# A change to a kernel

A Trainium2 kernel in raw Bass. Each change is traced through the code before it is run; then its result is given, and at the end why.

## The inputs

From the reference program:

~~~python
kernel_name = 'mk_macaron_d1_jaxref_r4_4d6790'
~~~

The reference program's inputs, by name, type and shape:

~~~text
L0_attn_hidden_states: float32 [8, 512, 512]
L0_attn_w_q: float32 [512, 512]
L0_attn_w_kv: float32 [64, 512]
L0_attn_w_proj: float32 [512, 512]
L0_attn_b_proj: float32 [512]
L0_ffn_w_gate: float32 [512, 2048]
L0_ffn_w_up: float32 [512, 2048]
L0_ffn_w_down: float32 [2048, 512]
~~~

## The kernel

This version passes the check below. Parts that the changes do not touch are left out, as marked.

~~~python
from contextlib import ExitStack
import concourse.bass as bass
from concourse import mybir
F32 = mybir.dt.float32
F32R = mybir.dt.float32r
BF16 = mybir.dt.bfloat16
ALU = mybir.AluOpType
ACT = mybir.ActivationFunctionType
AX = mybir.AxisListType
P = 128
EPS = 1e-5
MASKED = 3.0e38
def macaron_kernel(nc, x_in, w_gu, w_d, w_q, w_kv, w_p, b_p, rotary, out):
    BATCHES, S, D = x_in.shape
    KD = D // P
    NCH, NR = w_gu.shape[0], w_gu.shape[1]
    TT = S // P
    NB = 2
    GROUPS = BATCHES // NB
    STEPS = NCH * NB
    HD = w_kv.shape[2] // 2
    HEADS = D // HD
    HG = P // HD
    NHG = HEADS // HG
# ... lines 25 to 29 left out
    at = [(nc.sbuf_base + 63) // 64 * 64]
    def to_line():
        at[0] = (at[0] + LINE - 1) // LINE * LINE
    def place(name, shape, dt):
        size = 1
        for s in shape[1:]:
            size *= s
        size *= 2 if dt == BF16 else 4
        t = nc.alloc_sbuf_tensor_at(name, shape, dt, offset=at[0])
        at[0] += (size + 31) // 32 * 32
        return t
    halves = place("halves", [P, TT], F32)
    stats = place("stats", [P, NB, TT, 6], F32)
# ... lines 43 to 49 stand in the diff
    ident = place("ident", [P, P], F32)
    x_sb = place("x_sb", [P, 2, NB * TT, D], F32)
    xnt_h = place("xnt_h", [P, NB, KD, S], F32R)
    xnt_l = place("xnt_l", [P, NB, KD, S], F32R)
# ... lines 54 to 73 left out
    at[0] = shared_end
    wq_h = place("wq_h", [P, KD, D], F32R)
    wq_l = place("wq_l", [P, KD, D], F32R)
    wp_h = place("wp_h", [P, KD, D], F32R)
    wp_l = place("wp_l", [P, KD, D], F32R)
    wkv_h = place("wkv_h", [P, KD, 2 * HD], F32R)
    wkv_l = place("wkv_l", [P, KD, 2 * HD], F32R)
    rot = place("rot", [P, TT, 4, HD], F32)
    bias = place("bias", [P, D], F32)
    kvt = place("kvt", [2 * HD, S], F32)
    kvtok = place("kvtok", [P, 2, TT, 2, HD], F32)
    krot = place("krot", [P, 2, TT, HD], F32)
# ... lines 86 to 95 stand in the diff
    att = place("att", [P, D], F32)
    raw_p_at = at[0]
    raw_p = place("raw_p", [P, KD, D], F32)
    at[0] = raw_p_at
# ... lines 100 to 105 left out
    with ExitStack() as ctx:
        def sem(name):
            return ctx.enter_context(nc.semaphore(name))
        def sems(name, n):
            return [sem(f"{name}{i}") for i in range(n)]
        bank = [ctx.enter_context(nc.psum_tensor(f"bank{i}", [P, 512], F32)) for i in range(8)]
# ... lines 112 to 145 left out
        kvt_done = sem("kvt_done")
        kv_turned = sem("kv_turned")
        kvtok_done = sem("kvtok_done")
        k_step = sem("k_step")
# ... lines 150 to 155 stand in the diff
        qt_done = sem("qt_done")
        score_done = sem("score_done")
        masked = sem("masked")
        exp_done = sem("exp_done")
# ... lines 160 to 163 left out
        rsum_done = sem("rsum_done")
        rwide_done = sem("rwide_done")
        r_turned = sem("r_turned")
        rt_done = sem("rt_done")
        att_done = sem("att_done")
        att_h_done = sem("att_h_done")
# ... lines 170 to 178 left out
        def ln_aggregate(v, m, slot):
            v.wait_ge(ln_stat, m * 2 * TT + TT)
            passed(v, passed_vector)
            for t in range(TT):
                v.bn_aggr(meanvar[:, slot, t], stats[:, slot, t]).then_inc(ln_stat, 1)
        def ln_normalise(v, m, slot, t, x):
# ... lines 185 to 188 left out
            v.tensor_scalar(xn[:, t % 2], x, meanvar[:, slot, t, 0:1], rstd[:, slot, t:t + 1],
                            ALU.subtract, ALU.mult).then_inc(xn_done, 1)
        def ln_lo(v, m, slot, t, ps):
            tok = slice(t * P, (t + 1) * P)
            v.wait_ge(xnt_h_done, m * TT + t + 1)
            v.tensor_tensor(xnt_l[:, slot, :, tok], ps[:, :].rearrange("p (k n) -> p k n", k=KD),
                            xnt_h[:, slot, :, tok].bitcast(F32), ALU.subtract).then_inc(xnt_done, 1)
        def ln_hi(a, m, slot, t, ps):
            a.wait_ge(xn_turned, m * TT + t + 3)
            a.copy(xnt_h[:, slot, :, t * P:(t + 1) * P],
                   ps[:, :].rearrange("p (k n) -> p k n", k=KD)).then_inc(xnt_h_done, 1)
        def ln_turn(pe, m, t, ps):
            pe.wait_ge(xn_done, m * TT + t + 1)
            for k in range(KD):
                last = pe.transpose(ps[:, k * P:(k + 1) * P], xn[:, t % 2, k * P:(k + 1) * P], ident[:, :])
            last.then_inc(xn_turned, 1)
        def ln_gpsimd(g, m, slot):
            g.wait_ge(ln_stat, m * 2 * TT + 2 * TT)
            passed(g, passed_gpsimd)
            g.tensor_scalar(var_eps[:, :], meanvar[:, slot, :, 1], EPS, None, ALU.add).then_inc(rstd_step, 1)
            g.wait_ge(rstd_step, m * 2 + 1)
            g.tensor_tensor(rstd[:, slot], var_eps[:, :], halves[:, :], ALU.pow).then_inc(rstd_step, 1)
        def ffn_phase(phase, src, dst, m0, load_next=None):
# ... lines 212 to 215 left out
            GATE, UP, DOWN = 0, 2, 4
            AFTER = ((0,), (1,), (2, 3), ())
            with nc.Block() as blk:
# ... lines 219 to 272 left out
                def _(pe):
                    def gate_up(n, b, chunk, between=None):
                        for r in range(NR):
                            if b == 0:
                                pe.wait_ge(wgu_done, chunk * NR + r + 1)
                            for kind, done, free, banks in ((0, gate_done, silu_done, GATE), (1, up_done, h_done, UP)):
                                pe.wait_ge(free, n * NR + r + 1)
                                ps = bank[banks + r % 2][:, :]
# ... lines 281 to 404 left out
                def _(v):
# ... lines 406 to 429 left out
                    def prune(n):
# ... lines 431 to 443 left out
                        v.tensor_tensor(ksum[:, :, :], wide, first[:, :, :], ALU.add).then_inc(rank_step, 1)
# ... lines 445 to 448 left out
                        for r, (count, least, op) in enumerate(rules):
                            v.scalar_tensor_tensor(out=h[:, r], in0=count, scalar=least, in1=h[:, r], op0=op,
                                                   op1=ALU.mult).then_inc(pruned, 1)
# ... lines 452 to 464 left out
                    def group(g, par, last, first=False):
# ... lines 466 to 468 left out
                        nxt = (g + 1) % 2
# ... lines 470 to 542 left out
        def attention_phase(src, dst, m0):
            src_t, dst_t = tiles(src), tiles(dst)
            UNITS = NHG * TT
            ALL = BATCHES * UNITS
            SCORES, TURNS = 0, 4
            outs, spare = bank[6], bank[7]
            HALF = HD // 2
# ... lines 550 to 560 stand in the diff
                return x4[:, B % SLOTS, t]
            def att_of(B):
                return (xnt_h[:, 1], xnt_l[:, 1]) if B % 2 == 0 else (att2_h[:, :, :], att2_l[:, :, :])
# ... lines 564 to 570 stand in the diff
            def by_vector(i, j):
                return j in ON_VECTOR[i]
# ... lines 573 to 581 stand in the diff
            for t in range(TT):
# ... lines 583 to 608 stand in the diff
                    def load(B):
                        sp.dma_start(x4[:, B % SLOTS], src_t[B]).then_inc(ax_loaded[B % SLOTS], 16)
                    def store(B):
# ... lines 612 to 616 left out
                    sp.dma_start(rot[:, :, :, :], rotary).then_inc(aw_loaded[2], 16)
                    load(1)
                    sp.dma_start(raw_p[:, :, :], w_p).then_inc(aw_loaded[3], 16)
                    sp.dma_start(bias[:, :], b_p.to_broadcast([P, D])).then_inc(aw_loaded[4], 16)
# ... lines 621 to 627 left out
                    sp.wait_ge(ax_stored, (BATCHES - 1) * TT * 16)
# ... lines 629 to 631 left out
                    sp.wait_ge(ax_stored, BATCHES * TT * 16)
                @blk.gpsimd
                def _(g):
                    def add_bias(B, t):
# ... lines 636 to 660 stand in the diff
                    g.affine_select(out=causal[:, S - P:S], in_=causal[:, S - P:S], compare_op=ALU.is_ge, fill=MASKED, base=0,
                                    pattern=[[-1, P]], channel_multiplier=1).then_inc(causal_done, 1)
                    for t in range(TT):
                        finish_q(0, t)
# ... lines 665 to 671 left out
                def _(pe):
                    class Spare:
                        sem, value = None, None
                    class Turns:
                        at = 0
                        drained = [None, None]
                    def take_spare(drained_by, value):
                        if Spare.sem is not None:
                            pe.wait_ge(Spare.sem, Spare.value)
                        Spare.sem, Spare.value = drained_by, value
                    def take_turn(key, drained_by, value):
                        b = Turns.at % 2
                        assert bank_of[key] is bank[TURNS + b]
                        if Turns.drained[b] is not None:
                            pe.wait_ge(*Turns.drained[b])
                        Turns.drained[b] = (drained_by, value)
                        Turns.at += 1
                        return bank_of[key]
# ... lines 690 to 703 stand in the diff
                        ps = take_turn(("kv", B), kvtok_done, B + 1)
                        for t in range(TT):
                            last = pe.transpose(ps[:, t * 2 * HD:(t + 1) * 2 * HD], kvt[:, t * P:(t + 1) * P],
                                                ident[0:2 * HD, 0:2 * HD])
                        last.then_inc(kv_turned, 1)
                    def turn_k(B):
                        pe.wait_ge(k_step, (B + 1) * KSTEP)
                        ps = take_turn(("k", B), kt_done, B + 1)
# ... lines 712 to 725 stand in the diff
                            pe.wait_ge(q_finished, (B + 1) * TT)
                        ps = take_turn(("q", B, hg), qt_done, B * NHG + hg + 1)
                        for t in range(TT):
                            last = pe.transpose(ps[:, t * P:(t + 1) * P], qrot[:, t, hg * P:(hg + 1) * P], ident[:, :])
                        last.then_inc(qt_turned, 1)
                    def turn_sums(G):
                        pe.wait_ge(rwide_done, G + 1)
                        ps = take_turn(("r", G), rt_done, G + 1)
                        for t in range(TT):
                            last = pe.transpose(ps[:, t * P:(t + 1) * P], rwide[:, t].rearrange("p h d -> p (h d)"), ident[:, :])
# ... lines 736 to 743 stand in the diff
                        if K > 0:
# ... lines 745 to 751 stand in the diff
                        if j == 0:
# ... lines 753 to 766 stand in the diff
                        for j in range(i + 1):
# ... lines 768 to 790 stand in the diff
                                project_kv(B + 1, part)
                        elif what <= TT:
                            if B + 1 < BATCHES:
                                project_q(B + 1, what - 1, part)
                        elif B > 0:
                            t = what - 1 - TT
                            if part == 0:
                                take_spare(x_summed, (B - 1) * TT + t + 1)
# ... lines 799 to 808 stand in the diff
                        side(K, 1)
                        if K > 0:
                            weigh(K - 1)
# ... lines 812 to 859 stand in the diff
                        a.wait_ge(kv_done, B + 1)
                        a.copy(kvt[:, :], spare[0:2 * HD, :]).then_inc(kvt_done, 1)
                    def drain_kvtok(B):
                        a.wait_ge(kv_turned, B + 1)
                        a.copy(kvtok[:, B % 2], bank_of["kv", B][:, 0:TT * 2 * HD].rearrange("p (t c d) -> p t c d", t=TT, c=2)
                               ).then_inc(kvtok_done, 1)
                    def drain_k(B):
                        a.wait_ge(k_turned, B + 1)
# ... lines 868 to 893 stand in the diff
                            a.wait_ge(att_done, G)
                        a.copy(rt[:, :], bank_of["r", G][:, :]).then_inc(rt_done, 1)
                    def cast_output(G):
                        a.wait_ge(att_done, G + 1)
# ... lines 898 to 929 stand in the diff
                    for t in range(TT):
                        hi_x(0, t)
                    drain_kv(0)
                    drain_kvtok(0)
# ... lines 934 to 946 stand in the diff
                    def cut_weights(i, hi, lo, raw, k=None):
                        ks = slice(0, KD) if k is None else slice(k, k + 1)
                        v.wait_ge(aw_h_done, i + 1)
                        v.tensor_tensor(lo[:, ks], raw[:, ks], hi[:, ks].bitcast(F32), ALU.subtract).then_inc(aw_done, 1)
                    def rotate(x, dst, tmp, cos, sin, step):
                        v.tensor_tensor(dst, x, cos, ALU.mult).then_inc(step, 1)
                        v.tensor_tensor(tmp[:, :, 0:HALF], x[:, :, HALF:HD], sin[:, :, 0:HALF], ALU.mult).then_inc(step, 1)
                        v.tensor_tensor(tmp[:, :, HALF:HD], x[:, :, 0:HALF], sin[:, :, HALF:HD], ALU.mult).then_inc(step, 1)
                    def stat(B, t):
                        if t == 0:
                            v.wait_ge(ax_loaded[B % SLOTS], (B // SLOTS + 1) * 16)
                        ln_stat_tile(v, 0, t, x_of(B, t))
                    def normalise(B, t):
                        ln_normalise(v, B + m0, 0, t, x_of(B, t))
                    def lo_x(B, t):
                        ln_lo(v, B + m0, 0, t, bank_of["x", B, t])
                    def keys(B):
                        v.wait_ge(kvtok_done, B + 1)
                        rotate(kvtok[:, B % 2, :, 0], krot[:, 0], krot[:, 1], rot[:, :, 2], rot[:, :, 3], k_step)
                        v.wait_ge(k_step, B * KSTEP + 3)
                        v.tensor_tensor(krot[:, 0], krot[:, 0], krot[:, 1], ALU.add).then_inc(k_step, 1)
                        if B > 0:
# ... lines 969 to 990 stand in the diff
                    def invert_sums(G):
                        v.wait_ge(exp_done, (G + 1) * TT * HG)
                        if G > 0:
                            v.wait_ge(rwide_done, G)
                        v.reciprocal(rsum[:, :, :], sums[:, G % 2]).then_inc(rsum_done, 1)
                    def scale_output(G):
                        v.wait_ge(pv_done, G + 1)
                        v.wait_ge(rt_done, G + 1)
                        if G > 0:
                            v.wait_ge(att_l_done, G)
                        v.tensor_tensor(att[:, :], outs[:, :], rt[:, :], ALU.mult).then_inc(att_done, 1)
                    def add_output(B, t, ps):
# ... lines 1003 to 1037 stand in the diff
                    ln_aggregate(v, m0, 0)
                    cut_weights(0, wkv_h, wkv_l, raw_kv)
                    for t in range(TT):
                        normalise(0, t)
                        if t >= 1:
                            lo_x(0, t - 1)
                            cut_weights(1, wq_h, wq_l, raw_q, t - 1)
                    lo_x(0, TT - 1)
# ... lines 1046 to 1065 stand in the diff
                    h_of, l_of = att_of(BATCHES - 1)
                    v.wait_ge(att_h_done, ALL // TT)
                    v.tensor_tensor(l_of[:, NHG - 1], att[:, :], h_of[:, NHG - 1].bitcast(F32), ALU.subtract).then_inc(att_l_done, 1)
                    for t in range(TT):
                        add_output(BATCHES - 1, t, bank[SCORES + t])
        with nc.Block() as blk:
            @blk.gpsimd
            def _(g):
                g.memset(halves[:, :], -0.5).then_inc(const_pool, 1)
                g.memset(ident[:, :], 0.0).then_inc(const_pool, 1)
# ... lines 1076 to 1084 left out
def kernel(**inputs):
# ... lines 1086 to 1090 left out
    B, S, D = x.shape
    I = inputs["L0_ffn_w_gate"].shape[1]
    NR, J = 4, 128
    NCH, K = I // (NR * J), D // 128
# ... lines 1095 to 1099 left out
    HD = inputs["L0_attn_w_kv"].shape[0] // 2
# ... lines 1101 to 1129 left out
~~~

## The check

Each version is built for the chip and then run in the instruction-level simulator with its race detector on. The run must end, and the outputs must be finite and agree with the reference within bounds. A version can fail by a data race, a semaphore race, a deadlock, NaN or inf, wrong values, a read of memory that it has not written, or a refusal by the build. The simulator fills memory that was never written with NaN and refuses most reads of bytes that still belong to an earlier tile. The race detector takes semaphore waits and drains, with what follows from them, as order. Queue order serves between TensorE's matmuls and transposes, except in the row-tile case below; on another engine it does not order a compute instruction's write after an earlier compute instruction's read, whatever the distance. It also counts as data races, when nothing orders them, two engines on one PSUM bank and 32-partition quadrant, reads included; two matmuls from different row tiles of one tiling mode into one bank and quadrant; and two Pool instructions in which different Q7 cores both read or both write the same 16 partitions, the cores being counted from each operand's start partition. A wait on an engine's compute instruction covers its earlier compute instructions. Most reads of SBUF or PSUM bytes last written under another tensor's name are refused, padding included.

## Change 1, to the kernel above

~~~diff
--- before.py
+++ after.py
@@ -43,7 +43,7 @@
     meanvar = place("meanvar", [P, NB, TT, 2], F32)
     var_eps = place("var_eps", [P, TT], F32)
     rstd = place("rstd", [P, NB, TT], F32)
-    nmax = place("nmax", [P, 2, TT], F32)
+    nmax = place("nmax", [P, 3, TT], F32)
     sums = place("sums", [P, 2, HG, TT], F32)
     rsum = place("rsum", [P, HG, TT], F32)
     to_line()
@@ -86,10 +86,11 @@
     kwide = place("kwide", [P, TT, HG, HD], F32)
     kt = place("kt", [P, 2, S], F32)
     qrot = place("qrot", [P, TT, D], F32)
-    qtmp = place("qtmp", [P, 2, D], F32)
-    qt = place("qt", [P, 2, NHG, S], F32)
+    qraw = place("qraw", [P, 2, D], F32)
+    qtmp = place("qtmp", [P, D], F32)
+    qt = place("qt", [P, NHG, S], F32)
     causal = place("causal", [P, S], F32)
-    probs = place("probs", [P, 2, HG, S], F32)
+    probs = place("probs", [P, 3, HG, S], F32)
     pt = place("pt", [P, 2, TT, HG, P], F32)
     rwide = place("rwide", [P, TT, HG, HD], F32)
     rt = place("rt", [P, D], F32)
@@ -150,6 +151,7 @@
         k_turned = sem("k_turned")
         kt_done = sem("kt_done")
         q_done = sem("q_done")
+        q_copied = sem("q_copied")
         q_rotated = sem("q_rotated")
         q_finished = sem("q_finished")
         qt_turned = sem("qt_turned")
@@ -550,11 +552,19 @@
             KSTEP, QSTEP = 5, 3
             SLOTS = 4
             x4 = x_sb[:, :, :, :].rearrange("p a (b t) d -> p (a b) t d", t=TT)
-            ON_VECTOR = ((), (1,), (1,), (1,))
-            TURN_X, TURN_KV, TURN_K, TURN_Q = (0, 1), 3, 6, (10, 11)
-            ROTATE = {5: 0, 6: 1, 8: 2, 9: 3}
-            SUM = {11: 0, 12: 1, 14: 2, 15: 3}
-            STATS = {7: (0,), 10: (1,), 13: (2, 3)}
+            AHEAD = 3
+            ORDER = (3, 0, 2, 1)
+            ON_VECTOR = ((), (1,), (1,), (1, 3))
+            TURN_X, TURN_KV, TURN_K, TURN_Q = {11: 0, 12: 1, 13: 2, 14: 3}, 1, 4, {10: (0, 1), 12: (2, 3)}
+            PERIOD, PARTS = 7, 5
+            STATS = {3: 0, 5: 1, 7: 2, 8: 3}
+            ROTATE = {3: 0, 5: 1, 6: 2, 8: 3}
+            SPARE_FREE = {}
+            for n in range(1, 1 + 2 * TT):
+                k, place_in = divmod(n * PERIOD + PARTS - 1, 4)
+                SPARE_FREE[(k, place_in) if place_in < 3 else (k + 1, 0)] = n
+            def row_of(K):
+                return ORDER[K % TT]
             def width(i):
                 return (i + 1) * P
             def x_of(B, t):
@@ -564,7 +574,7 @@
             def heads_of(ap):
                 return ap.rearrange("p (h d) -> p h d", d=HD)
             def blocks_before(K, of):
-                one = [sum(1 for j in range(i + 1) if of(i, j)) for i in range(TT)]
+                one = [sum(1 for j in range(i + 1) if of(i, j)) for i in ORDER]
                 return K // TT * sum(one) + sum(one[:K % TT])
             def turned_by(K, j):
                 return blocks_before(K, lambda i, j: True) + j + 1
@@ -573,9 +583,10 @@
             def by_scalar(i, j):
                 return j not in ON_VECTOR[i]
             def copies_of(K, j):
-                mine = by_vector if by_vector(K % TT, j) else by_scalar
+                i = row_of(K)
+                mine = by_vector if by_vector(i, j) else by_scalar
                 return (pt_vector if mine is by_vector else pt_scalar,
-                        blocks_before(K, mine) + sum(1 for n in range(j + 1) if mine(K % TT, n)))
+                        blocks_before(K, mine) + sum(1 for n in range(j + 1) if mine(i, n)))
             bank_of = {}
             def next_turn(key):
                 bank_of[key] = bank[TURNS + len(bank_of) % 2]
@@ -583,26 +594,24 @@
                 next_turn(("x", 0, t))
             next_turn(("kv", 0))
             next_turn(("k", 0))
-            for hg in range(NHG):
-                next_turn(("q", 0, hg))
+            for t in range(TT):
+                next_turn(("q", 0, t))
+                next_turn(("x", 1, t))
             for K in range(ALL):
                 nxt, k = K // UNITS + 1, K % UNITS
-                if k % TT == 0 and K > 0:
-                    next_turn(("r", K // TT - 1))
-                for j in range(K % TT + 1):
+                if k % TT == TT - 1:
+                    next_turn(("r", K // TT))
+                for j in range(row_of(K) + 1):
                     next_turn(("p", K, j))
+                if nxt + 1 < BATCHES and k in TURN_X:
+                    next_turn(("x", nxt + 1, TURN_X[k]))
                 if nxt < BATCHES:
-                    if k in TURN_X:
-                        next_turn(("x", nxt, 2 * k))
-                        next_turn(("x", nxt, 2 * k + 1))
                     if k == TURN_KV:
                         next_turn(("kv", nxt))
                     if k == TURN_K:
                         next_turn(("k", nxt))
-                    if k in TURN_Q:
-                        next_turn(("q", nxt, 2 * (k - TURN_Q[0])))
-                        next_turn(("q", nxt, 2 * (k - TURN_Q[0]) + 1))
-            next_turn(("r", ALL // TT - 1))
+                    for hg in TURN_Q.get(k, ()):
+                        next_turn(("q", nxt, hg))
             with nc.Block() as blk:
                 @blk.sync
                 def _(sp):
@@ -636,25 +645,52 @@
                         g.wait_ge(xn_done, (B + m0) * TT + t + 1)
                         g.tensor_tensor(x_of(B, t), x_of(B, t), bias[:, :], ALU.add).then_inc(x_biased, 1)
                     def finish_q(B, t):
-                        g.wait_ge(q_rotated, (B * TT + t + 1) * QSTEP)
-                        g.tensor_tensor(qrot[:, t], qrot[:, t], qtmp[:, t % 2], ALU.add).then_inc(q_finished, 1)
-                    def low_output(G):
+                        n = B * TT + t
+                        g.wait_ge(q_rotated, (n + 1) * QSTEP)
+                        if B > 0:
+                            g.tensor_tensor(qrot[:, t], qrot[:, t], qtmp[:, :], ALU.add).then_inc(q_finished, 1)
+                        else:
+                            g.tensor_tensor(qrot[:, t], qrot[:, t], qraw[:, t % 2], ALU.add).then_inc(q_finished, 1)
+                    def rotate_q(B, t):
+                        n = B * TT + t
+                        g.wait_ge(q_copied, n - TT + 1)
+                        g.wait_ge(q_finished, n)
+                        if t == 0:
+                            g.wait_ge(qt_turned, B * NHG)
+                        cos = rot[:, t, 0].unsqueeze(1).to_broadcast([P, HEADS, HD])
+                        sin = rot[:, t, 1].unsqueeze(1).to_broadcast([P, HEADS, HD])
+                        q, tmp = heads_of(qraw[:, t % 2]), heads_of(qtmp[:, :])
+                        g.tensor_tensor(heads_of(qrot[:, t]), q, cos, ALU.mult).then_inc(q_rotated, 1)
+                        g.tensor_tensor(tmp[:, :, 0:HALF], q[:, :, HALF:HD], sin[:, :, 0:HALF], ALU.mult).then_inc(q_rotated, 1)
+                        g.tensor_tensor(tmp[:, :, HALF:HD], q[:, :, 0:HALF], sin[:, :, HALF:HD], ALU.mult).then_inc(q_rotated, 1)
+                        finish_q(B, t)
+                    def widen(G):
+                        g.wait_ge(rsum_done, G + 1)
+                        if G > 0:
+                            g.wait_ge(r_turned, G)
+                        g.tensor_copy(rwide[:, :, :, :], rsum[:, :, :].rearrange("p h t -> p t h").unsqueeze(3)
+                                      .to_broadcast([P, TT, HG, HD])).then_inc(rwide_done, 1)
+                    def part_output(G):
                         h_of, l_of = att_of(G // NHG)
+                        g.wait_ge(att_done, G + 1)
+                        g.tensor_copy(h_of[:, G % NHG], att[:, :]).then_inc(att_h_done, 1)
                         g.wait_ge(att_h_done, G + 1)
                         g.tensor_tensor(l_of[:, G % NHG], att[:, :], h_of[:, G % NHG].bitcast(F32), ALU.subtract).then_inc(att_l_done, 1)
                     def step(K):
                         B, k = divmod(K, UNITS)
                         nxt = B + 1
                         if k % TT == 1 and K > TT:
-                            low_output(K // TT - 1)
+                            part_output(K // TT - 1)
+                        if k % TT == 2:
+                            widen(K // TT)
                         if nxt < BATCHES:
-                            if k == 3:
+                            if k in ROTATE:
+                                rotate_q(nxt, ROTATE[k])
+                            if k == 11:
                                 for t in range(TT):
                                     add_bias(nxt, t)
-                            if k in ROTATE:
-                                finish_q(nxt, ROTATE[k])
-                        if k == 13 and B + 2 < BATCHES:
-                            ln_gpsimd(g, B + 2 + m0, 0)
+                        if k == 9 and nxt + 1 < BATCHES:
+                            ln_gpsimd(g, nxt + 1 + m0, 0)
                     g.memset(causal[:, :], 0.0).then_inc(causal_done, 1)
                     ln_gpsimd(g, m0, 0)
                     g.wait_ge(causal_done, 1)
@@ -690,14 +726,19 @@
                     def turn_x(B, t):
                         ps = take_turn(("x", B, t), xnt_done, (B + m0) * TT + t + 1)
                         ln_turn(pe, B + m0, t, ps)
-                    def project_kv(B, k):
-                        if k == 0:
+                    def part_of(part):
+                        every = [(k, n) for k in range(KD) for n in range(3)]
+                        return every[part * len(every) // PARTS:(part + 1) * len(every) // PARTS]
+                    def project_kv(B, part):
+                        if part == 0:
                             pe.wait_ge(xnt_done, (B + m0) * TT + TT)
                             take_spare(kvt_done, B + 1)
-                        for n, (w, x) in enumerate(((wkv_h, xnt_h), (wkv_l, xnt_h), (wkv_h, xnt_l))):
+                        terms = ((wkv_h, xnt_h), (wkv_l, xnt_h), (wkv_h, xnt_l))
+                        for k, n in part_of(part):
+                            w, x = terms[n]
                             last = pe.matmul(spare[0:2 * HD, :], w[:, k], x[:, 0, k], start=(k == n == 0),
                                              stop=(k == KD - 1 and n == 2))
-                        if k == KD - 1:
+                        if part == PARTS - 1:
                             last.then_inc(kv_done, 1)
                     def turn_kv(B):
                         pe.wait_ge(kvt_done, B + 1)
@@ -712,14 +753,19 @@
                         for t in range(TT):
                             last = pe.transpose(ps[:, t * P:(t + 1) * P], kwide[:, t].rearrange("p c d -> p (c d)"), ident[:, :])
                         last.then_inc(k_turned, 1)
-                    def project_q(B, t, k):
-                        if k == 0:
-                            take_spare(q_rotated, (B * TT + t + 1) * QSTEP)
+                    def project_q(B, t, part):
+                        if part == 0:
+                            if B == 0:
+                                take_spare(q_rotated, (t + 1) * QSTEP)
+                            else:
+                                take_spare(q_copied, (B - 1) * TT + t + 1)
                         tok = slice(t * P, (t + 1) * P)
-                        for n, (x, w) in enumerate(((xnt_h, wq_h), (xnt_h, wq_l), (xnt_l, wq_h))):
+                        terms = ((xnt_h, wq_h), (xnt_h, wq_l), (xnt_l, wq_h))
+                        for k, n in part_of(part):
+                            x, w = terms[n]
                             last = pe.matmul(spare[:, :], x[:, 0, k, tok], w[:, k], start=(k == n == 0),
                                              stop=(k == KD - 1 and n == 2))
-                        if k == KD - 1:
+                        if part == PARTS - 1:
                             last.then_inc(q_done, 1)
                     def turn_q(B, hg):
                         if hg == 0:
@@ -736,8 +782,8 @@
                         last.then_inc(r_turned, 1)
                     def scores(K):
                         B, k = divmod(K, UNITS)
-                        hg, i = divmod(k, TT)
-                        if i == 0:
+                        hg, i = k // TT, row_of(K)
+                        if k % TT == 0:
                             pe.wait_ge(qt_done, B * NHG + hg + 1)
                         if k == 0:
                             pe.wait_ge(kt_done, B + 1)
@@ -745,7 +791,7 @@
                             pe.wait_ge(masked, K * HG)
                         for s in range(HG):
                             rows = slice(s * HD, (s + 1) * HD)
-                            last = pe.matmul(bank[SCORES + s][:, 0:width(i)], qt[rows, B % 2, hg, i * P:(i + 1) * P],
+                            last = pe.matmul(bank[SCORES + s][:, 0:width(i)], qt[rows, hg, i * P:(i + 1) * P],
                                              kt[rows, B % 2, 0:width(i)], start=True, stop=True)
                         last.then_inc(score_done, 1)
                     def turn_probs(K, j):
@@ -753,14 +799,14 @@
                             pe.wait_ge(exp_done, (K + 1) * HG)
                         ps = take_turn(("p", K, j), *copies_of(K, j))
                         for s in range(HG):
-                            last = pe.transpose(ps[:, s * P:(s + 1) * P], probs[:, K % 2, s, j * P:(j + 1) * P], ident[:, :])
+                            last = pe.transpose(ps[:, s * P:(s + 1) * P], probs[:, K % 3, s, j * P:(j + 1) * P], ident[:, :])
                         last.then_inc(p_turned, 1)
                     def weigh(K):
                         B, k = divmod(K, UNITS)
-                        i = k % TT
+                        i = row_of(K)
                         pe.wait_ge(pt_scalar, blocks_before(K + 1, by_scalar))
                         pe.wait_ge(pt_vector, blocks_before(K + 1, by_vector))
-                        if i == 0 and K >= TT:
+                        if k % TT == 0 and K >= TT:
                             pe.wait_ge(att_done, K // TT)
                         if k == 0:
                             pe.wait_ge(kvtok_done, B + 1)
@@ -768,23 +814,24 @@
                             for s in range(HG):
                                 last = pe.matmul(outs[s * HD:(s + 1) * HD, i * P:(i + 1) * P], kvtok[:, B % 2, j, 1],
                                                  pt[:, K % 2, j, s], start=(j == 0), stop=(j == i))
-                        if i == TT - 1:
+                        if k % TT == TT - 1:
                             last.then_inc(pv_done, 1)
-                    def project_out(B, t, k, ps):
+                    def project_out(B, t, part, ps):
                         h_of, l_of = att_of(B)
-                        if t == 0 and k == 0:
+                        if t == 0 and part == 0:
                             pe.wait_ge(att_l_done, (B + 1) * NHG)
                         tok = slice(t * P, (t + 1) * P)
-                        for n, (a, w) in enumerate(((h_of, wp_h), (h_of, wp_l), (l_of, wp_h))):
+                        terms = ((h_of, wp_h), (h_of, wp_l), (l_of, wp_h))
+                        for k, n in part_of(part):
+                            a, w = terms[n]
                             last = pe.matmul(ps[:, :], a[:, k, tok], w[:, k], start=(k == n == 0),
                                              stop=(k == KD - 1 and n == 2))
-                        if k == KD - 1:
+                        if part == PARTS - 1:
                             last.then_inc(proj_done, 1)
                     def side(K, place):
                         B, k = divmod(K, UNITS)
-                        at = (k - 2) * 4 + place - 2
-                        what, part = divmod(at, 6)
-                        if at < 0 or part >= KD or what > 2 * TT:
+                        what, part = divmod(k * 4 + place, PERIOD)
+                        if part >= PARTS or what > 2 * TT:
                             return
                         if what == 0:
                             if B + 1 < BATCHES:
@@ -799,10 +846,10 @@
                             project_out(B - 1, t, part, spare)
                     def step(K):
                         B, k = divmod(K, UNITS)
-                        i, nxt = k % TT, B + 1
+                        i, nxt = row_of(K), B + 1
                         side(K, 0)
-                        if i == 0 and K > 0:
-                            turn_sums(K // TT - 1)
+                        if k % TT == TT - 1:
+                            turn_sums(K // TT)
                         turn_probs(K, 0)
                         if i >= 1:
                             turn_probs(K, 1)
@@ -812,48 +859,46 @@
                         for j in range(2, i + 1):
                             turn_probs(K, j)
                         side(K, 2)
-                        if K + 2 < ALL:
-                            scores(K + 2)
-                        side(K, 3)
+                        if nxt + 1 < BATCHES and k in TURN_X:
+                            turn_x(nxt + 1, TURN_X[k])
                         if nxt < BATCHES:
-                            if k in TURN_X:
-                                turn_x(nxt, 2 * k)
-                                turn_x(nxt, 2 * k + 1)
                             if k == TURN_KV:
                                 turn_kv(nxt)
                             if k == TURN_K:
                                 turn_k(nxt)
-                            if k in TURN_Q:
-                                turn_q(nxt, 2 * (k - TURN_Q[0]))
-                                turn_q(nxt, 2 * (k - TURN_Q[0]) + 1)
+                        if K + AHEAD < ALL:
+                            scores(K + AHEAD)
+                        side(K, 3)
+                        if nxt < BATCHES:
+                            for hg in TURN_Q.get(k, ()):
+                                turn_q(nxt, hg)
                     for t in range(TT):
                         turn_x(0, t)
                     pe.wait_ge(aw_done, 1 + KD)
-                    for k in range(KD):
-                        project_kv(0, k)
-                    for k in range(KD):
-                        project_q(0, 0, k)
+                    for part in range(PARTS):
+                        project_kv(0, part)
+                    for part in range(PARTS):
+                        project_q(0, 0, part)
                     turn_kv(0)
                     for t in range(1, TT - 1):
-                        for k in range(KD):
-                            project_q(0, t, k)
+                        for part in range(PARTS):
+                            project_q(0, t, part)
                     turn_k(0)
-                    for k in range(KD):
-                        project_q(0, TT - 1, k)
-                    for hg in range(NHG):
-                        turn_q(0, hg)
-                        if hg == 0:
-                            scores(0)
-                    scores(1)
+                    for part in range(PARTS):
+                        project_q(0, TT - 1, part)
+                    for t in range(TT):
+                        turn_q(0, t)
+                        turn_x(1, t)
+                        if t < AHEAD:
+                            scores(t)
                     pe.wait_ge(aw_done, 2 + KD)
                     for K in range(ALL):
                         step(K)
-                    turn_sums(ALL // TT - 1)
                     weigh(ALL - 1)
                     pe.wait_ge(masked, ALL * HG)
                     for t in range(TT):
-                        for k in range(KD):
-                            project_out(BATCHES - 1, t, k, bank[SCORES + t])
+                        for part in range(PARTS):
+                            project_out(BATCHES - 1, t, part, bank[SCORES + t])
                 @blk.scalar
                 def _(a):
                     def drain_kv(B):
@@ -868,26 +913,20 @@
                         a.copy(kt[:, B % 2], bank_of["k", B][:, :]).then_inc(kt_done, 1)
                     def drain_q(B, hg):
                         a.wait_ge(qt_turned, B * NHG + hg + 1)
-                        a.copy(qt[:, B % 2, hg], bank_of["q", B, hg][:, :]).then_inc(qt_done, 1)
+                        a.copy(qt[:, hg], bank_of["q", B, hg][:, :]).then_inc(qt_done, 1)
                     def hi_x(B, t):
                         ln_hi(a, B + m0, 0, t, bank_of["x", B, t])
                     def exps(K, s):
                         if K >= ALL:
                             return
-                        G, i = divmod(K, TT)
-                        row = probs[:, K % 2, s, 0:width(i)]
+                        G, i = K // TT, row_of(K)
+                        row = probs[:, K % 3, s, 0:width(i)]
                         a.wait_ge(masked, K * HG + s + 1)
-                        a.activation(row, row, ACT.Exp, bias=nmax[:, K % 2, s:s + 1], scale=-1.0,
+                        a.activation(row, row, ACT.Exp, bias=nmax[:, K % 3, s:s + 1], scale=-1.0,
                                      accum_out=sums[:, G % 2, s, i:i + 1]).then_inc(exp_done, 1)
                     def copy_turned(K, j):
                         a.wait_ge(p_turned, turned_by(K, j))
                         a.copy(pt[:, K % 2, j], bank_of["p", K, j][:, :].rearrange("p (s n) -> p s n", n=P)).then_inc(pt_scalar, 1)
-                    def widen(G):
-                        a.wait_ge(rsum_done, G + 1)
-                        if G > 0:
-                            a.wait_ge(r_turned, G)
-                        a.copy(rwide[:, :, :, :], rsum[:, :, :].rearrange("p h t -> p t h").unsqueeze(3)
-                               .to_broadcast([P, TT, HG, HD])).then_inc(rwide_done, 1)
                     def drain_sums(G):
                         a.wait_ge(r_turned, G + 1)
                         if G > 0:
@@ -898,32 +937,26 @@
                         a.copy(att_of(G // NHG)[0][:, G % NHG], att[:, :]).then_inc(att_h_done, 1)
                     def step(K):
                         B, k = divmod(K, UNITS)
-                        i, nxt = k % TT, B + 1
-                        mine = [j for j in range(i + 1) if by_scalar(i, j)]
+                        nxt = B + 1
+                        mine = [j for j in range(row_of(K) + 1) if by_scalar(row_of(K), j)]
                         if nxt < BATCHES:
+                            if k == TURN_KV:
+                                drain_kv(nxt)
                             if k == TURN_KV + 1:
                                 drain_kvtok(nxt)
                             if k == TURN_K + 1:
                                 drain_k(nxt)
-                            if k - 1 in TURN_X:
-                                hi_x(nxt, 2 * (k - 1))
-                                hi_x(nxt, 2 * (k - 1) + 1)
-                            if k - 1 in TURN_Q:
-                                drain_q(nxt, 2 * (k - 1 - TURN_Q[0]))
-                                drain_q(nxt, 2 * (k - 1 - TURN_Q[0]) + 1)
-                        exps(K + 1, 0)
-                        if i == 0 and K > 0:
-                            drain_sums(K // TT - 1)
+                            for hg in TURN_Q.get(k - 1, ()):
+                                drain_q(nxt, hg)
+                        if nxt + 1 < BATCHES and k - 1 in TURN_X:
+                            hi_x(nxt + 1, TURN_X[k - 1])
+                        exps(K + AHEAD - 1, 0)
+                        if k % TT == TT - 1:
+                            drain_sums(K // TT)
                         for s in range(1, HG):
                             if s - 1 < len(mine):
                                 copy_turned(K, mine[s - 1])
-                            if s == 2 and i == 1 and K > TT:
-                                cast_output(K // TT - 1)
-                            exps(K + 1, s)
-                        if k == TURN_KV and nxt < BATCHES:
-                            drain_kv(nxt)
-                        if i == TT - 1:
-                            widen(K // TT)
+                            exps(K + AHEAD - 1, s)
                     for i, (ld, hi, raw) in enumerate(((0, wkv_h, raw_kv), (1, wq_h, raw_q))):
                         a.wait_ge(aw_loaded[ld], 16)
                         a.copy(hi[:, :, :], raw).then_inc(aw_h_done, 1)
@@ -934,13 +967,14 @@
                     drain_k(0)
                     a.wait_ge(aw_loaded[3], 16)
                     a.copy(wp_h[:, :, :], raw_p[:, :, :]).then_inc(aw_h_done, 1)
-                    for hg in range(NHG):
-                        drain_q(0, hg)
-                    for s in range(HG):
-                        exps(0, s)
+                    for t in range(TT):
+                        drain_q(0, t)
+                        hi_x(1, t)
+                    for K in range(AHEAD - 1):
+                        for s in range(HG):
+                            exps(K, s)
                     for K in range(ALL):
                         step(K)
-                    drain_sums(ALL // TT - 1)
                     cast_output(ALL // TT - 1)
                 @blk.vector
                 def _(v):
@@ -969,22 +1003,27 @@
                             v.wait_ge(k_turned, B)
                         v.wait_ge(k_step, B * KSTEP + 4)
                         v.tensor_copy(kwide[:, :, :, :], krot[:, 0].unsqueeze(2).to_broadcast([P, TT, HG, HD])).then_inc(k_step, 1)
-                    def rotate_q(B, t):
-                        v.wait_ge(q_done, B * TT + t + 1)
-                        if B * TT + t >= 2:
-                            v.wait_ge(q_finished, B * TT + t - 1)
+                    def copy_q(B, t):
+                        n = B * TT + t
+                        v.wait_ge(q_done, n + 1)
+                        v.wait_ge(q_finished, TT if B == 1 and t < 2 else n - 1)
+                        v.tensor_copy(qraw[:, t % 2], spare[:, :]).then_inc(q_copied, 1)
+                    def rotate_first_q(t):
+                        v.wait_ge(q_done, t + 1)
+                        if t >= 2:
+                            v.wait_ge(q_finished, t - 1)
                         cos = rot[:, t, 0].unsqueeze(1).to_broadcast([P, HEADS, HD])
                         sin = rot[:, t, 1].unsqueeze(1).to_broadcast([P, HEADS, HD])
-                        rotate(heads_of(spare[:, :]), heads_of(qrot[:, t]), heads_of(qtmp[:, t % 2]), cos, sin, q_rotated)
+                        rotate(heads_of(spare[:, :]), heads_of(qrot[:, t]), heads_of(qraw[:, t % 2]), cos, sin, q_rotated)
                     def mask_scores(K):
                         if K >= ALL:
                             return
-                        w = width(K % TT)
+                        w = width(row_of(K))
                         v.wait_ge(score_done, K + 1)
                         for s in range(HG):
-                            v.tensor_tensor_reduce(out=probs[:, K % 2, s, 0:w], in0=bank[SCORES + s][:, 0:w], in1=causal[:, S - w:S],
+                            v.tensor_tensor_reduce(out=probs[:, K % 3, s, 0:w], in0=bank[SCORES + s][:, 0:w], in1=causal[:, S - w:S],
                                                    scale=1.0, scalar=MASKED, op0=ALU.add, op1=ALU.min,
-                                                   accum_out=nmax[:, K % 2, s:s + 1]).then_inc(masked, 1)
+                                                   accum_out=nmax[:, K % 3, s:s + 1]).then_inc(masked, 1)
                     def copy_turned(K, j):
                         v.wait_ge(p_turned, turned_by(K, j))
                         v.tensor_copy(pt[:, K % 2, j], bank_of["p", K, j][:, :].rearrange("p (s n) -> p s n", n=P)).then_inc(pt_vector, 1)
@@ -1003,35 +1042,41 @@
                         v.wait_ge(proj_done, B * TT + t + 1)
                         v.wait_ge(x_biased, B * TT + t + 1)
                         v.tensor_tensor(x_of(B, t), x_of(B, t), ps[:, :], ALU.add).then_inc(x_summed, 1)
+                    def free_spare(K, stage):
+                        B, k = divmod(K, UNITS)
+                        n = SPARE_FREE.get((k, stage))
+                        if n is None:
+                            return
+                        if n <= TT:
+                            if B + 1 < BATCHES:
+                                copy_q(B + 1, n - 1)
+                        elif B > 0:
+                            add_output(B - 1, n - 1 - TT, spare)
                     def step(K):
                         B, k = divmod(K, UNITS)
-                        i, nxt = k % TT, B + 1
-                        if i == TT - 1:
+                        i, nxt = row_of(K), B + 1
+                        free_spare(K, 0)
+                        if nxt + 1 < BATCHES and k - 1 in TURN_X:
+                            lo_x(nxt + 1, TURN_X[k - 1])
+                        if 1 in ON_VECTOR[i]:
+                            copy_turned(K, 1)
+                        free_spare(K, 1)
+                        if nxt + 1 < BATCHES:
+                            if k in STATS:
+                                stat(nxt + 1, STATS[k])
+                            if k == 8:
+                                ln_aggregate(v, nxt + 1 + m0, 0)
+                            if k + 1 in TURN_X:
+                                normalise(nxt + 1, TURN_X[k + 1])
+                        if 3 in ON_VECTOR[i]:
+                            copy_turned(K, 3)
+                        if nxt < BATCHES and k == TURN_KV + 1:
+                            keys(nxt)
+                        free_spare(K, 2)
+                        mask_scores(K + AHEAD)
+                        if k % TT == TT - 2:
                             invert_sums(K // TT)
-                        if nxt < BATCHES and k - 1 in TURN_X:
-                            for t in (2 * (k - 1), 2 * (k - 1) + 1):
-                                lo_x(nxt, t)
-                                if t + 2 < TT:
-                                    normalise(nxt, t + 2)
-                        for j in ON_VECTOR[i]:
-                            copy_turned(K, j)
-                        if nxt < BATCHES:
-                            if k in ROTATE:
-                                rotate_q(nxt, ROTATE[k])
-                            if k == TURN_KV + 1:
-                                keys(nxt)
-                        if B > 0 and k in SUM:
-                            add_output(B - 1, SUM[k], spare)
-                        mask_scores(K + 2)
-                        if B + 2 < BATCHES:
-                            for t in STATS.get(k, ()):
-                                stat(B + 2, t)
-                            if k == 13:
-                                ln_aggregate(v, B + 2 + m0, 0)
-                            if k == UNITS - 1:
-                                normalise(B + 2, 0)
-                                normalise(B + 2, 1)
-                        if i == 0 and K > 0:
+                        if k % TT == 0 and K > 0:
                             scale_output(K // TT - 1)
                     for t in range(TT):
                         stat(0, t)
@@ -1046,20 +1091,25 @@
                     cut_weights(1, wq_h, wq_l, raw_q, TT - 1)
                     v.wait_ge(aw_loaded[2], 16)
                     v.wait_ge(aw_done, 1)
-                    rotate_q(0, 0)
+                    rotate_first_q(0)
                     keys(0)
                     for t in range(1, TT):
-                        rotate_q(0, t)
+                        rotate_first_q(t)
                         stat(1, t - 1)
                     stat(1, TT - 1)
                     ln_aggregate(v, m0 + 1, 0)
+                    normalise(1, 0)
+                    normalise(1, 1)
                     v.wait_ge(causal_done, 2)
                     v.wait_ge(aw_done, 1 + KD)
-                    mask_scores(0)
-                    cut_weights(2, wp_h, wp_l, raw_p)
-                    mask_scores(1)
-                    normalise(1, 0)
-                    normalise(1, 1)
+                    for t in range(TT):
+                        lo_x(1, t)
+                        if t + 2 < TT:
+                            normalise(1, t + 2)
+                        if t < AHEAD:
+                            mask_scores(t)
+                        if t == 0:
+                            cut_weights(2, wp_h, wp_l, raw_p)
                     for K in range(ALL):
                         step(K)
                     scale_output(ALL // TT - 1)
~~~

### Trace

1. The hunks in diff order.
   - Space: `nmax` and `probs` go to three slots. `qtmp` splits into `qraw` (2×D) and `qtmp` (D). `qt` loses its batch slot.
   - Semaphore: `q_copied` is new.
   - Tables: `AHEAD = 3`, `ORDER = (3,0,2,1)`, new turn, stats and rotate tables, and `SPARE_FREE`. The turn list for banks 4 and 5 is reordered.
   - Pool: gains `rotate_q`, `widen` and `part_output`.
   - PE: projections run in five parts, scores run three ahead, x is turned one batch earlier.
   - Scalar: `exps(K + AHEAD - 1)`; `widen` and the in-loop cast are removed.
   - Vector: `copy_q`, `free_spare`, new placement of the norm work, new prologue.

2. Space. With S = D = 512, TT = KD = NHG = HG = 4 and HD = 32, `probs` grows by 8192 bytes and `qt` shrinks by 8192. `qraw` plus `qtmp` is 6144 against 4096, and `nmax` goes from 32 to 64 bytes. Net growth is 2080 bytes plus line rounding. The total includes lines left out (54 to 73, 100 to 105), so it cannot be formed; a small risk remains.

3. Turn order. The list per K is r at k%4==3, the p blocks, x, kv, k, then q. PE step order is `turn_sums`, `turn_probs` 0, 1, 2.., `turn_x`, `turn_kv`, `turn_k`, scores, `turn_q`. They agree. The prologue list x0..x3, kv, k, then q/x pairs matches `turn_q(0, t)`, `turn_x(1, t)`. The assert in `take_turn` holds.

4. Does `mask_scores(K+3)` overwrite `probs[K%3]` too early? It waits `score_done` K+4. PE issues `scores(K+3)` in step K after every `turn_probs(K, j)`, and a wait on an engine's compute instruction covers its earlier compute instructions. `nmax[K%3]` is read by the exp, which `turn_probs(K,0)` waited for through `exp_done`. Closed for both.

5. Row order. For i = 3 Scalar copies j = 0, 2 and Vector 1, 3; the Scalar loop has three places. For i = 2 Scalar copies 0, 2; for i = 0 or 1 it copies 0. `blocks_before` sums over ORDER, so K = 0 gives 2 and 2, and K = 1 gives 3 and 2. `weigh` waits those totals. In `pt[K%2]` the last reader `weigh(K-2)` precedes `turn_probs(K, 0)` on PE, so `p_turned` covers it. In bank 6 each row finishes before the next `start`, which by the Trainium skill's PSUM page clears bits and not data, so other columns survive. The group's first row now waits `att_done`.

6. `qt` is single-buffered. `turn_q` for hg 0, 1 comes in step 10, after scores up to k = 13; their readers were k = 0..7. For hg 2, 3 it comes in step 12 after `scores` of k = 15. Scalar's `qt_turned` wait therefore covers every old reader. The next batch's first score is issued in step 13 and waits for the drain made in Scalar step 11. Closed.

7. Spare bank. Part 4 of item n falls at 7n+4: 11, 18, 25, 32, 39, 46, 53, 60. `SPARE_FREE` gives (3,0), (4,2), (6,1), (8,0), (10,0), (11,2), (13,1), (15,0). Part 0 of the following items falls at 14, 21, 28, 35, 42, 49, 56, i.e. (3,2), (5,1), (7,0), (8,3), (10,2), (12,1), (14,0), each after the matching drain. KV ends at (1,0), is drained in Scalar step 1, and q starts at (1,3). No cycle arises, and `take_spare` carries `q_copied` (B-1)*4+t+1, which is the count `copy_q` gives.

8. Pool query rotation. First trip B=1, t=0, n=4: `q_copied` 1, `q_finished` 4, `qt_turned` 4. `finish_q` waits `q_rotated` 15; Vector gave 12 and Pool 3. Is the shared semaphore a race? Pool's first increment follows `q_copied`, hence Vector's twelve. `qtmp` reuse waits `q_finished` n, which is the previous add. `qraw[t%2]` reuse waits n-1, or 4 for the first copy, which covers `finish_q(0, 3)`. `rot` was waited for by Vector before its first copy. All operands start at partition 0, so each Pool core keeps its own partitions.

9. Sums. Scalar finishes group G's exps in step 4G+1, Vector inverts in 4G+2, Pool widens in 4G+2, PE turns in 4G+3, Scalar drains in 4G+3, and Vector scales in 4G+4. `rwide` reuse waits `r_turned` G, `rsum` waits `rwide_done` G, `rt` waits `att_done` G. No wait points forward. For `sums[G%2]`, Vector masks the first row of G+2 in step 4G+5, after the reciprocal, and the exp waits for that.

10. `part_output` moves the cast to Pool, SBUF to SBUF, which is legal there. Pool waits `att_done`, then its own `att_h_done`; `att` is rewritten only after `att_l_done`. Scalar's single last cast follows through `att_done`, so the mixed increments on `att_h_done` are ordered. The old readers of the batch's h/l pair finished before `pv_done`, which `att_done` implies.

11. Norm of batch B+2. The last readers of `xnt_h[:, 0]` end with `project_q` at (8,0); x turns in steps 11 to 14 and `hi_x` waits `xn_turned`. Stats in 3, 5, 7, 8, aggregate in 8, Pool in 9, normalise in 10 to 13, `lo_x` in 12 to 15, and `project_kv` at the next k = 0. `meanvar` was last read by a normalise that Vector's `xnt_h_done` wait covers. The load loop is left out; the old code needed the same batch at k = 7 while its sums ran to k = 15, so the slot depends only on B-2.

12. Prologue. PE goes q0, x0, score 0, q1, x1, score 1. Turn x1 needs `lo_x(1,0)`, which Vector does before mask 0. Score 1 needs mask 0, before `lo_x(1,1)`. Turn x2 needs normalise 2, already issued, and `lo_x(1,1)`. Turn x3 needs `lo_x(1,2)`, before mask 2. Pool's norm of batch 1 is in left-out lines, unchanged. The wait `aw_done` 1+KD still precedes the first mask, and so the first mask's write of `probs`.

13. Weighing. The riskiest new access is the overwrite of single-buffered `qt`; PE issuing `scores` of k = 15 before `turn_q` in step 12 closes it, with the `qt_turned` wait. No order, count or bank failed. What remains is the unformed space total and hidden lines. The forecast is a pass.

Verdict before the run: it passes the check (chance of passing: 82 in 100).

### Result

The version deadlocked.

~~~text
DeadlockException: Deadlock detected!
simulate(): machine quiescent with 38 timeline(s) still parked — deadlock:
  core 0 I-13453: parked on SemWait { wait: SyncWait { sync_type: semaphore, id: 165, ant_name: Some("qt_turned"), wait_mode: sem_ge_imm, wait_value: Some(8), wait_reg: None }, receive_overhead_ns: 8 }
  core 0 I-15193: parked on SemWait { wait: SyncWait { sync_type: semaphore, id: 125, ant_name: Some("xnt_h_done"), wait_mode: sem_ge_imm, wait_value: Some(42), wait_reg: None }, receive_overhead_ns: 7 }
[cut]
~~~

## Trying a fix

The printed waits belong to one cycle; the list is cut. `xnt_h_done` 42 is Vector's `lo_x(2, 1)` in step 13 (likely `m0` is 8), and `qt_turned` 8 is Scalar's `drain_q(1, 3)` in step 13. In step 12 PE turns `x(2, 1)`, `q(1, 2)` and `q(1, 3)`. The banks alternate, so `q(1, 3)` takes x's bank and waits for `xnt_done` 42 from `lo_x(2, 1)`. That needs `hi_x(2, 1)`, which the change put behind `drain_q(1, 3)` on Scalar, which needs `q(1, 3)` turned. Trace step 3 compared the order of turns, not of drains. Scalar has to drain x first, as PE turned it; this moves only two copies and leaves the turn list alone. Elsewhere in the loop no Scalar step holds both kinds, and the prologue already drains in turn order.

~~~diff
--- before.py
+++ after.py
@@ -947,8 +947,9 @@
                             if k == TURN_K + 1:
                                 drain_k(nxt)
+                        if nxt + 1 < BATCHES and k - 1 in TURN_X:
+                            hi_x(nxt + 1, TURN_X[k - 1])
+                        if nxt < BATCHES:
                             for hg in TURN_Q.get(k - 1, ()):
                                 drain_q(nxt, hg)
-                        if nxt + 1 < BATCHES and k - 1 in TURN_X:
-                            hi_x(nxt + 1, TURN_X[k - 1])
                         exps(K + AHEAD - 1, 0)
                         if k % TT == TT - 1:
~~~

In step 13 `hi_x(2, 1)` now needs only the x turn that PE issued before both q turns. Vector's `lo_x(2, 1)` then frees the bank, `q(1, 3)` is turned, and Scalar drains it. No count or space changes; `xn_turned` and `qt_turned` still guard `xnt_h` and `qt`. The risk is a fault hidden after step 13: output projections and sums of batch 1 on, or the left-out load order. Traced through the printed lines, those waits point backwards. Chance of passing: 85 in 100.

The patched version passed the check.

The pass confirms that the order of Scalar's drains was the fault and that nothing behind it fails the check; the patched version was not run on a chip. The patch cures the fault. No wait is added and the change stays whole; at `k` = 13 the two query copies now stand behind the x copy. Scalar did not have to drain x first of all: `hi_x(2, 1)` has only to stand before `drain_q(1, 3)`, since `q(1, 2)` takes the other bank and does not wait for x. That `m0` is 8 remains a guess at a left-out call, and the patch does not use it.

## Why change 1 failed

The deciding rule is in the code: each engine stops at its wait, and `take_turn` frees a bank only through its last drain, so in a two-bank rotation no engine may wait for turn n + 2, or for later PE work, ahead of its part in draining turn n. Before the change, `TURN_X` was (0, 1) and `TURN_Q` (10, 11), with no step in common, and Scalar's `hi_x` stood first. A chip would likely hang too: the Trainium skill's page on debugging hangs names unsatisfiable semaphore waits as a cause.

The trace in hindsight. Step 3 is where it was missed. It compared the `next_turn` list with PE's order and stopped at "The assert in `take_turn` holds." The assert checks only which bank is used; `pe.wait_ge(*Turns.drained[b])` was not followed to the engine that drains. Step 11 noted that "`hi_x` waits `xn_turned`", but not what stands before `hi_x` on Scalar.

The facts were printed. `TURN_X` has 12: 1 and `TURN_Q` has 12: (2, 3), and 12 is the only key in both tables. At `k - 1` = 10 queries are turned without an x tile, so that step shows nothing. The diff also put Scalar's `hi_x` below the query drains, where the lines it removed had it above them.

Step 12 followed the waits across engines for the prologue, where query and x turns alternate, and did not repeat this for the same two kinds of turn in the step loop. Step 13's "No order, count or bank failed" is therefore false: the order of Scalar's drains failed.

To carry over. When a change puts several kinds of tile through a two-bank rotation in one step, list the turns in order and check that each draining engine reaches the drain of turn n before any wait on turn n + 2 or on PE work after it, especially at a step value that occurs in two schedule tables.
